# Per-image depthwise filtering, then a selective state-space scan over image pixels

A Trainium2 kernel in raw Bass, and a series of changes to it. Each change is traced through the code, then its result is given.

After per-image statistics and convolution, the filtered images lie in a DRAM scratch tensor and are processed as `NU` = 128 units of `T` = 512 pixels. Each unit has 64 scan steps: four chunks of `NS` = 16 states. For every step the tensor engine broadcasts a B row and a C row into PSUM banks 0 to 3, the scalar engine makes the decay and copies the C row to `csb`, the vector engine forms `drive` and scans into `hst`, GpSimd multiplies by C into `prod`, and the tensor engine sums the products in bank 4 for `y_end` to read. Each compute engine's `emit` walks 64 slots and places its steps by fixed leads and lags; front steps run a half-unit ahead and back steps a half-unit behind, through banks 5 to 7. Counting semaphores such as `q_exp`, `q_scan`, `q_prod` and `q_sum` order the engines, and the rings of `RING` or `DEEP` slots, apart from `drive`, which the vector engine both writes and reads, are reused after a wait on the reader's count.

## The inputs

The reference program's inputs, by name, type and shape:

~~~text
x: float32 [4, 256, 128, 128]
L0_conv_w_conv: float32 [9, 256]
L0_conv_gamma: float32 [9]
L0_conv_beta: float32 [9]
L1_conv_g_norm: float32 [256]
L1_conv_b_norm: float32 [256]
L1_conv_g_norm1: float32 [64]
L1_conv_b_norm1: float32 [64]
L1_conv_W_in: float32 [256, 64]
L1_conv_W_conv: float32 [128, 1, 4]
L1_conv_b_conv: float32 [128]
L1_conv_W_xproj: float32 [36, 128]
L1_conv_W_dt: float32 [128, 4]
L1_conv_b_dt: float32 [128]
L1_conv_A_log: float32 [128, 16]
L1_conv_D_par: float32 [128]
L1_conv_W_outp: float32 [64, 128]
L1_conv_skip_scale: float32 [1]
L1_conv_W_fc1: float32 [256, 64]
L1_conv_b_fc1: float32 [256]
L1_conv_W_fc2: float32 [64, 256]
L1_conv_b_fc2: float32 [64]
L1_conv_W_out: float32 [256, 256]
L1_conv_bn_g: float32 [256]
L1_conv_bn_b: float32 [256]
L1_conv_bn_mean: float32 [256]
L1_conv_bn_var: float32 [256]
~~~

## The kernel

This version passes the check below. Parts that the changes do not touch are left out, as marked.

~~~python
from contextlib import ExitStack
import concourse.bass as bass
from concourse import mybir
F32 = mybir.dt.float32
BF16 = mybir.dt.bfloat16
ALU = mybir.AluOpType
ACT = mybir.ActivationFunctionType
AX = mybir.AxisListType
NB, CH, HH, WW = 4, 256, 128, 128
HW = HH * WW
P = 128
NJ = CH // P
NI = NB * NJ
KK = 9
EPS = 1e-5
DM, DI, NS, KC, RK = 64, 128, 16, 4, 4
T = 512
NU = NB * HW // T
UPB = HW // T
NQ = 2 * NS
PX = 2048
NP = HW // PX
PR = PX // WW
PE_TAPS = (0, 1, 2, 3)
DVE_TAPS = (4, 5, 6, 7, 8)
RING = 4
EXP_LN = "natural_log_exp_and_others"
LEAD_B, LEAD_C, LEAD_EXP, LEAD_CC, LEAD_DRV, LAG = 2, -1, 4, -1, 1, 6
DEEP = 8
ADDED = (2, 6, 10, 14)
F_Z, F_ZC, F_CONV, F_SILU, F_DT, F_DTV, F_E, F_BC = 9, 10, 12, 17, 18, 19, 20, 20
F_W, F_LN, F_REST, F_HI, F_RES, F_MID, F_LO, F_DTU = 21, 22, 22, 21, 22, 23, 24, 24
B_OUTP, B_YMC, B_YSQ, B_YVAR, B_YRSTD, B_YN = 10, 11, 12, 13, 14, 15
B_FC1, B_FC1C, B_GELU, B_FC2, B_XI, B_XK = 24, 25, 29, 31, 32, 33
U_LOADX, U_WOUT, U_FIN, U_RES = 2, 33, 36, 38
U_HAT, U_MEAN, U_CEN, U_SQ, U_VAR, U_RSTD, U_XN, U_SHIFT = 34, 35, 36, 37, 38, 39, 40, 41
def split_slot(slot):
    return slot // (2 * NQ), slot % (2 * NQ)
def build(nc, x, w_conv, gamma, beta, g_norm, b_norm, g_norm1, b_norm1, W_inT, W_cv, b_conv, W_xp, W_xpT, W_dtT,
          b_dt, A_log, D_par, W_outpT, skip, W_fc1T, b_fc1, W_fc2T, b_fc2, W_outT, bn_g, bn_b, bn_m, bn_v, out):
    with ExitStack() as ctx:
        def sb(name, shape, dt=F32):
            return ctx.enter_context(nc.sbuf_tensor(name, shape, dt))
        def sem(name):
            return ctx.enter_context(nc.semaphore(name))
        PS = ctx.enter_context(nc.psum_tensor("PS", [P, 8, 512], F32))
        x1s = nc.dram_tensor("x1_scratch", (NU, P, NJ, T), F32, kind="Internal").ap()
        AW = 4096 + 3 * 8 * T + 6 * T
        XR0, XR1 = 18 * WW, 18 * 130
        arena = sb("arena", [P, AW])
        xa = [arena[:, i * PX:(i + 1) * PX] for i in range(4)]
        xb = [arena[:, i * XR0:(i + 1) * XR0].rearrange("p (r c) -> p r c", c=WW) for i in range(2)]
        o = 2 * XR0
        xh = [arena[:, o + i * XR1:o + (i + 1) * XR1].rearrange("p (r c) -> p r c", c=130) for i in range(2)]
        o += 2 * XR1
        x1t = [arena[:, o + i * PX:o + (i + 1) * PX] for i in range(2)]
        assert o + 2 * PX <= AW
        def ring(k):
            return arena[:, k * RING * T:(k + 1) * RING * T].rearrange("p (r t) -> p r t", t=T)
        drive, csb = [ring(k) for k in range(2)]
        o = 2 * RING * T
        decay, hst, prod = [arena[:, o + k * DEEP * T:o + (k + 1) * DEEP * T].rearrange("p (r t) -> p r t", t=T)
                            for k in range(3)]
        o += 3 * DEEP * T
        xres = arena[:, o:o + 2 * T]
        gel = [arena[:, o + 2 * T:o + 4 * T], arena[:, o + 4 * T:o + 6 * T]]
        assert o + 6 * T <= AW
        ident = sb("ident", [P, P])
        grp8 = sb("grp8", [P, P])
        ones = sb("ones", [P, P])
        mean256 = sb("mean256", [P, P])
        half64 = sb("half64", [P, P])
        sel = sb("sel", [3 * 2 * NS, 2 * NS, P], BF16)
        zrow = sb("zrow", [P, 130])
        wcT = sb("wcT", [P, NJ, KK])
        gam = sb("gam", [P, KK])
        bet = sb("bet", [P, KK])
# ... lines 78 to 82 left out
        wdx = sb("wdx", [P, P])
        wbc = sb("wbc", [P, 3 * 2 * NS])
        wop = sb("wop", [P, DM])
        wsum = sb("wsum", [P, 1])
# ... lines 87 to 94 left out
        c_bf = cols[:, 30:32]
        aneg = sb("aneg", [P, NS])
        keep = sb("keep", [P, NU])
        keepc = sb("keepc", [P, 1])
        pooled = arena[:, 4 * PX:4 * PX + NI * 256].rearrange("p (i w) -> p i w", i=NI)
        bnst = sb("bnst", [P, 32, 6])
        mvt = sb("mvt", [P, 2])
# ... lines 102 to 110 left out
        dgw = sb("dgw", [P, 2, len(PE_TAPS), P])
        init = sb("init", [P, 4 * NS])
        xl = sb("xl", [P, 2 * T])
        xhat = sb("xhat", [P, NJ, T])
# ... lines 115 to 121 left out
        sz = sb("sz", [P, 2, 2 * T])
        dt = sb("dt", [P, 2, 2 * T])
        du = sb("du", [P, 2, 2 * T])
        rlu = sb("rlu", [P, 2 * T])
        vab = sb("vab", [P, 2 * T])
        res3 = sb("res3", [DM, 2 * T])
        spl = sb("spl", [3 * 2 * NS, 2, 2 * T], BF16)
        ytmp = sb("ytmp", [P, T])
        yz = sb("yz", [P, 2, T])
        ymc = sb("ymc", [P, T])
        ysq = sb("ysq", [P, T])
        yrs = ysq
        yn = sb("yn", [P, T])
        wlog = sb("wlog", [P, 2 * T])
        sq = wlog[:, :].rearrange("p (j t) -> p j t", j=NJ)
        wrest = sb("wrest", [P, T])
        s_w = sem("weights_loaded")
        s_cst = sem("constants_made")
        s_za = sem("fill_done")
        s_aload = [sem(f"a_loaded{i}") for i in range(4)]
        s_aused = sem("a_used")
        s_dv = sem("dve_step")
        s_gp = sem("gn_to_pe")
        s_pg = sem("pe_to_gn")
        s_ga = sem("gn_to_act")
        s_ag = sem("act_to_gn")
        s_prep = sem("weights_ready")
        s_an = sem("a_negated")
        s_pp = sem("prep_from_pe")
        s_bload = [sem(f"b_loaded{i}") for i in range(2)]
        s_bused = sem("b_used")
# ... lines 153 to 159 left out
        s_x1free = sem("x1_buffer_free")
        u_free = sem("u_result_buffer_free")
        s_bst = sem("b_step")
        s_coef = sem("coefs_ready")
        s_c = sem("stage_c_start")
        s_mv = sem("statistics_kept")
        s_keep = sem("keep_copied")
        q_b, q_c, q_exp, q_cc = sem("q_B_ready"), sem("q_C_ready"), sem("q_decay_ready"), sem("q_C_copied")
        q_drv, q_scan, q_prod, q_sum = sem("q_drive_ready"), sem("q_scanned"), sem("q_product_ready"), sem("q_summed")
        k_y, k_yz = sem("k_y_read"), sem("k_yz_ready")
        u_xl, u_hat, u_mean, u_cen = sem("u_x_loaded"), sem("u_hat"), sem("u_mean"), sem("u_centred")
        u_sq, u_var, u_rstd, u_xg, u_xn = sem("u_sq"), sem("u_var"), sem("u_rstd"), sem("u_xg"), sem("u_xn")
        u_ln, u_hist = sem("u_lnvar"), sem("u_hist")
        q_add, u_shift, p_w, p_rest, p_dtin = (sem("q_added"), [sem(f"u_shifted{j}") for j in range(NJ)], sem("p_1_plus_e"), sem("p_log_rest"),
                                               sem("p_dt_first_part"))
        u_wout, u_fin, u_res, u_xr, u_out = (sem("u_wout"), sem("u_fin"), sem("u_res"), sem("u_xres_loaded"),
                                             sem("u_stored"))
        p_z, p_zc, p_conv, p_silu = sem("p_z"), sem("p_z_copied"), sem("p_conv"), sem("p_silu")
        p_rl = sem("p_dt_positive")
        p_dt, p_dtv, p_ln, p_e, p_dts, p_u = (sem("p_dt"), sem("p_dt_read"), sem("p_ln"), sem("p_e"), sem("p_dt_sum"),
                                              sem("p_u"))
        p_bc, p_h, p_r, p_m, p_l = sem("p_bc"), sem("p_hi"), sem("p_rest"), sem("p_mid"), sem("p_lo")
        p_op, p_ymc, p_ysq, p_yvar, p_yln, p_yrs, p_yn = [sem(f"p_{n}") for n in
# ... lines 183 to 188 left out
        NW = 27
        block = ctx.enter_context(nc.Block())
        def wait(eng, s, v):
            if isinstance(v, int) and v <= 0:
                return
            eng.wait_ge(s, v)
        def exists(u):
            return not isinstance(u, int) or 0 <= u < NU
        def run(u, slot, step, at, j, c=None):
            home = j * NQ + (at - NQ if step in front_steps else at + NQ)
            du, s = split_slot(home)
            if s == slot and exists(u - du):
                step(u - du, j) if c is None else step(u - du, j, c)
        front_steps = []
        @block.sync
        def _(sp):
# ... lines 205 to 244 left out
            with sp.Fori(0, NB) as b:
                with sp.Fori(0, UPB) as t:
# ... lines 247 to 253 left out
                    sp.wait_ge(u_out, 16 * (u + 1))
                    sp.sem_inc(u_free, 1)
        @block.gpsimd
        def _(pool):
# ... lines 258 to 273 left out
            for r in range(3):
                pool.affine_select(out=sel[:, :, :], in_=sel[:, :, :], compare_op=ALU.not_equal, fill=1.0,
                                   base=-32 * r, pattern=[[-1, 2 * NS], [0, P]], channel_multiplier=1).then_inc(s_za, 1)
                k += 1
                pool.wait_ge(s_za, k)
# ... lines 279 to 281 left out
                    for k in range(NP):
                        pool.wait_ge(s_x1, b * (NJ * NP) + (j * NP + k + 1))
                        pool.dma_start(x1s[bass.ds(b * UPB + k * (PX // T), PX // T), :, j, :].rearrange("u p t -> p u t"),
                                       x1t[k % 2].rearrange("p (u t) -> p u t", t=T)).then_inc(s_st, 16)
                        pool.wait_ge(s_st, b * (16 * NJ * NP) + 16 * (j * NP + k + 1))
                        pool.sem_inc(s_x1free, 1)
            pool.wait_ge(s_coef, 1)
            pool.sem_inc(s_c, 1)
            def keep_flag(u):
                wait(pool, q_prod, u * (2 * NQ))
                pool.sem_inc(s_keep, 1)
                pool.tensor_copy(keepc[:, :], keep[:, bass.ds(u, 1)]).then_inc(s_keep, 1)
                pool.wait_ge(s_keep, 2 * u + 2)
            def product(u, q):
                g = u * (2 * NQ) + q
                n, r = q % NS, q % DEEP
                pool.wait_ge(q_scan, g + 1)
                pool.tensor_tensor(init[:, q:q + 1], hst[:, r, T - 1:T], keepc[:, :], ALU.mult)
                pool.wait_ge(q_cc, g + 1)
                if not (isinstance(u, int) and u == 0 and q < DEEP):
                    pool.wait_ge(q_sum, g - (DEEP - 1))
                pool.tensor_tensor(prod[:, q % DEEP, :], hst[:, r, :], csb[:, q % RING, :], ALU.mult).then_inc(q_prod, 1)
                if n in ADDED:
                    pool.wait_ge(q_prod, g + 1)
                    pool.tensor_tensor(prod[:, q % DEEP, :], prod[:, q % DEEP, :], prod[:, (q - 1) % DEEP, :],
                                       ALU.add).then_inc(q_add, 1)
            def dt_first(u, j, c):
                k = (2 * u + j) * 2 + c + 1
                pool.wait_ge(p_rest, k)
                t = slice(c * T, (c + 1) * T)
                pool.tensor_tensor(rlu[:, t], rlu[:, t], wrest[:, :], ALU.subtract).then_inc(p_dtin, 1)
            def emit(u):
                if not (isinstance(u, int) and not 0 <= u < NU):
                    keep_flag(u)
                for q in range(2 * NQ):
                    if not (isinstance(u, int) and not 0 <= u < NU):
                        product(u, q)
                    for j in range(2):
                        for c in range(2):
                            run(u, q, dt_first, F_REST + c, j, c)
            front_steps.append(dt_first)
            emit(-1)
            emit(0)
            with pool.Fori(1, NU - 1) as u:
                emit(u)
            emit(NU - 1)
        @block.scalar
        def _(act):
            act.wait_ge(s_w, 16 * (NW + 14))
            act.activation(aneg[:, :], aneg[:, :], ACT.Exp).then_inc(s_an, 1)
            def gn_sqrt(n):
                act.wait_ge(s_ga, n)
                act.activation(st[:, 5, :], st[:, 4, :], ACT.Sqrt).then_inc(s_ag, 1)
# ... lines 335 to 340 left out
            with act.Fori(0, NB) as b:
                for j in range(NJ):
                    for k in range(NP):
# ... lines 344 to 348 left out
                        if k == 0:
                            act.activation(xh[0][:, 0, :], zrow[:, :], ACT.Copy)
                        if k == NP - 1:
                            act.activation(xh[1][:, 17, :], zrow[:, :], ACT.Copy)
                        act.sem_inc(s_an, 1)
                        act.activation(xh[k % 2][:, lo:hi, 1:129], xb[k % 2][:, lo:hi, :], ACT.Identity,
# ... lines 355 to 359 left out
            def load_x(u):
                act.dma_start(xl[:, :].rearrange("p (a j t) -> p a j t", a=1, j=NJ),
                              x1s[bass.ds(u, 1)].rearrange("u p j t -> p u j t")).then_inc(u_xl, 16)
            def shift(u, j):
                act.wait_ge(u_xn, u * NJ + (j + 1))
                for c in range(2):
                    own, other = slice(c * DM, c * DM + DM), slice((1 - c) * DM, (1 - c) * DM + DM)
                    act.dma_start(xn[other, j, c, 1:3 + T], xn[own, j, c, 0:2 + T]).then_inc(u_shift[j], 16)
            def norm_sq(u):
                act.wait_ge(u_cen, u + 1)
                act.activation(sq[:, :, :], xhat[:, :, :], ACT.Square).then_inc(u_sq, 1)
            def norm_rstd(u):
                act.wait_ge(u_var, u + 1)
                act.activation(rstd[:, :], PS[:, 7, :], ACT.Ln, bias=c_eps).then_inc(u_ln, 1)
                act.wait_ge(u_ln, u + 1)
                act.activation(rstd[:, :], rstd[:, :], ACT.Exp, scale=-0.5).then_inc(u_rstd, 1)
            def silus(u, j):
                s = 2 * u + j
                wait(act, k_yz, 2 * s - 2)
                for c in range(2):
                    t = slice(c * T, (c + 1) * T)
                    act.wait_ge(p_zc, 2 * s + c + 1)
                    act.activation(sz[:, j, t], sz[:, j, t], ACT.Silu)
                act.wait_ge(p_conv, 2 * s + 2)
                act.activation(xc[:, j, :], PS[:, 5:7, :].rearrange("p a t -> p (a t)"), ACT.Silu,
                               bias=c_bconv).then_inc(p_silu, 1)
                act.preload_act_table_set(EXP_LN)
            def dt_exp(u, j, c):
                t, k = slice(c * T, (c + 1) * T), 2 * (2 * u + j) + c + 1
                act.wait_ge(p_dtv, k)
                act.activation(vab[:, t], vab[:, t], ACT.Exp, bias=c_bdt).then_inc(p_e, 1)
            def dt_log(u, j, c):
                t, k = slice(c * T, (c + 1) * T), 2 * (2 * u + j) + c + 1
                act.wait_ge(p_rest, k)
                act.activation(wlog[:, t], wlog[:, t], ACT.Ln).then_inc(p_ln, 1)
            def bc_hi(u, j, c):
                t, k = slice(c * T, (c + 1) * T), 2 * (2 * u + j) + c + 1
                act.wait_ge(p_bc, k)
                act.activation(spl[:, j, t], PS[0:96, 5 + c, :], ACT.Copy).then_inc(p_h, 1)
            def bc_mid(u, j, c):
                t, k = slice(c * T, (c + 1) * T), 2 * (2 * u + j) + c + 1
                act.wait_ge(p_r, k)
                act.activation(spl[0:64, j, t], res3[:, t], ACT.Copy).then_inc(p_m, 1)
            def y_sq(u, j):
                act.wait_ge(p_ymc, 2 * u + j + 1)
                act.activation(ysq[:, :], ymc[:, :], ACT.Square).then_inc(p_ysq, 1)
            def y_rstd(u, j):
                s = 2 * u + j
                act.wait_ge(p_yvar, s + 1)
                act.activation(yrs[:, :], PS[:, 7, :], ACT.Ln, bias=c_eps).then_inc(p_yln, 1)
                act.wait_ge(p_yln, s + 1)
                act.activation(yrs[:, :], yrs[:, :], ACT.Exp, scale=-0.5).then_inc(p_yrs, 1)
            def gelus(u, j):
                s = 2 * u + j
                act.wait_ge(p_f1, 4 * s + 4)
                act.wait_ge(p_f1c, s + 1)
                for h, c, src in ((0, 0, gel[0][:, 0:T]), (0, 1, PS[:, 6, :]), (1, 0, PS[:, 7, :]), (1, 1, PS[:, 5, :])):
                    ins = act.activation(gel[h][:, c * T:(c + 1) * T], src, ACT.Gelu, bias=c_bf[:, h:h + 1])
                ins.then_inc(p_gel, 1)
                act.preload_act_table_set(EXP_LN)
            def skip_path(u, j):
                s = 2 * u + j
                act.wait_ge(u_xg, NJ * u + j + 1)
                wait(act, p_xi, s - 1)
                act.activation(xk[:, j, :], xhat[:, j, :], ACT.Identity, bias=c_kb[:, j:j + 1],
                               scale=c_skip).then_inc(p_xk, 1)
            def final(u):
                act.wait_ge(u_wout, u + 1)
                act.wait_ge(u_free, u + 1)
                for h in range(2):
                    ins = act.activation(fin[:, h, :], PS[:, 5 + h, :], ACT.Silu, bias=c_shift[:, h:h + 1],
                                         scale=c_scale[:, h:h + 1])
                ins.then_inc(u_fin, 1)
                act.preload_act_table_set(EXP_LN)
            def decays(u, q):
                g = u * (2 * NQ) + q
                n, c, j = q % NS, q // NS % 2, q // NQ
                if n == 0:
                    act.wait_ge(p_u, 2 * (2 * u + j) + c + 1)
                if not (isinstance(u, int) and u == 0 and q < DEEP):
                    act.wait_ge(q_scan, g - (DEEP - 1))
                act.activation(decay[:, q % DEEP, :], dt[:, j, c * T:(c + 1) * T], ACT.Exp,
                               scale=aneg[:, n:n + 1]).then_inc(q_exp, 1)
            def copy_c(u, q):
                g = u * (2 * NQ) + q
                act.wait_ge(q_c, g + 1)
                if not (isinstance(u, int) and u == 0 and q < RING):
                    act.wait_ge(q_prod, g - (RING - 1))
                act.activation(csb[:, q % RING, :], PS[:, 2 + q % 2, :], ACT.Copy).then_inc(q_cc, 1)
            front_steps.extend([silus, dt_exp, dt_log, bc_hi, bc_mid])
            def emit(u):
                for slot in range(2 * NQ):
                    for step, lead in ((decays, LEAD_EXP), (copy_c, LEAD_CC)):
                        du, q = split_slot(slot + lead)
                        if exists(u + du):
                            step(u + du, q)
                    for step, at, du in ((load_x, U_LOADX, 1), (norm_sq, U_SQ, 1), (norm_rstd, U_RSTD, 1),
                                         (final, U_FIN, -1)):
                        if slot == at and exists(u + du):
                            step(u + du)
                    for j in range(2):
                        if slot == U_SHIFT + j and exists(u + 1):
                            shift(u + 1, j)
                        for c in range(2):
                            run(u, slot, dt_exp, F_E + c, j, c)
                            run(u, slot, dt_log, F_LN + c, j, c)
                            run(u, slot, bc_hi, F_HI + c, j, c)
                            run(u, slot, bc_mid, F_MID + c, j, c)
                        run(u, slot, silus, F_SILU, j)
                        run(u, slot, y_sq, B_YSQ, j)
                        run(u, slot, y_rstd, B_YRSTD, j)
                        run(u, slot, gelus, B_GELU, j)
                        if slot == j * NQ + B_XK - NQ:
                            if exists(u):
                                skip_path(u, j)
            emit(-1)
            emit(0)
            with act.Fori(1, NU - 1) as u:
                emit(u)
            emit(NU - 1)
            emit(NU)
        @block.tensor
        def _(pe):
            pe.wait_ge(s_cst, 4)
            pe.wait_ge(s_w, 16 * (NW + 14))
            pe.matmul(PS[:, 4, 0:P], wxp[:, :], wdt[:, :], start=True, stop=True)
            for h in range(2):
                for c in range(2):
# ... lines 488 to 491 left out
            def gn_pe(n):
                pe.wait_ge(s_gp, n)
                pe.matmul(PS[:, 0, 0:NI], grp8[:, :], st[:, 0, :], start=True, stop=True).then_inc(s_pg, 1)
                pe.wait_ge(s_gp, n + 1)
                pe.matmul(PS[:, 1, 0:NI], grp8[:, :], st[:, 3, :], start=True, stop=True).then_inc(s_pg, 1)
            gn_pe(1)
            pe.wait_ge(s_gp, 3)
            for b in range(NB):
                for h in range(2):
                    for j in range(NJ):
                        i = b * 2 + h
                        ins = pe.matmul(PS[:, 2, i * KK:(i + 1) * KK],
                                        pooled[:, b * NJ + j, h * P:(h + 1) * P], wcT[:, j, :],
                                        start=(i == 0 and j == 0), stop=(j == NJ - 1), skip_group_check=True)
            ins.then_inc(s_pg, 1)
            pe.wait_ge(s_gp, 4)
# ... lines 508 to 531 left out
            W = [PS[:, 5, :], PS[:, 6, :]]
            V = PS[:, 7, :]
            def norm_mean(u):
                pe.wait_ge(u_hat, u + 1)
                wait(pe, p_xi, 2 * u - 2)
                pe.matmul(V, mean256[:, :], xhat[:, 0, :], start=True, stop=False)
                pe.matmul(V, mean256[:, :], xhat[:, 1, :], start=False, stop=True).then_inc(u_mean, 1)
            def norm_var(u):
                pe.wait_ge(u_sq, u + 1)
                pe.matmul(V, mean256[:, :], sq[:, 0, :], start=True, stop=False)
                pe.matmul(V, mean256[:, :], sq[:, 1, :], start=False, stop=True).then_inc(u_var, 1)
            def proj_z(u, j, c):
                pe.wait_ge(u_xn, NJ * u + j + 1)
                if c == 0 and j == 0:
                    wait(pe, u_fin, u - 1)
                elif c == 0:
                    wait(pe, p_gel, 2 * u - 1)
                pe.matmul(W[c], win[c * DM:(c + 1) * DM, DI:], xn[c * DM:(c + 1) * DM, j, c, 3:],
                          start=True, stop=True).then_inc(p_z, 1)
            def conv(u, j, c, k):
                s = 2 * u + j
                if k == 0:
                    pe.wait_ge(p_zc, 2 * s + c + 1)
                    pe.wait_ge(u_shift[j], 32 * (u + 1))
                ins = pe.matmul(W[c], wconv[:, c, k, :], xn[:, j, c, 2 * k + 1:2 * k + 1 + T],
                                start=(k == 0), stop=(k == 1))
                if k == 1:
                    ins.then_inc(p_conv, 1)
            def proj_dt(u, j, c):
                pe.wait_ge(p_silu, 2 * u + j + 1)
                pe.matmul(W[c], wdx[:, :], xc[:, j, c * T:(c + 1) * T], start=True, stop=True).then_inc(p_dt, 1)
            def proj_bc(u, j, c):
                pe.wait_ge(p_dtv, 2 * (2 * u + j) + c + 1)
                pe.matmul(PS[0:96, 5 + c, :], wbc[:, :], xc[:, j, c * T:(c + 1) * T],
                          start=True, stop=True).then_inc(p_bc, 1)
            def out_proj(u, j):
                s = 2 * u + j
                pe.wait_ge(k_yz, 2 * s + 2)
                wait(pe, p_xi, s)
                if j == 0 and exists(u + 1) and not (isinstance(u, int) and u == NU - 1):
                    pe.wait_ge(u_ln, u + 2)
                for c in range(2):
                    ins = pe.matmul(PS[c * DM:(c + 1) * DM, 7, :], wop[:, :], yz[:, c, :], start=True, stop=True)
                ins.then_inc(p_op, 1)
            def y_var(u, j):
                pe.wait_ge(p_ysq, 2 * u + j + 1)
                pe.matmul(V, half64[:, :], ysq[:, :], start=True, stop=True).then_inc(p_yvar, 1)
            def fc1(u, j, i):
# ... lines 580 to 583 left out
                if i < 2:
# ... lines 585 to 588 left out
                    if j == 0:
                        wait(pe, u_fin, u)
                if i == 3:
                    pe.wait_ge(p_f1c, s + 1)
                pe.matmul(PS[:, bank, :], wfc1[c * DM:(c + 1) * DM, h * P:(h + 1) * P], yn[c * DM:(c + 1) * DM, :],
                          start=True, stop=True).then_inc(p_f1, 1)
            def s_is_front(u, j):
                return not (isinstance(u, int) and u == NU - 1)
            def fc2(u, j):
                pe.wait_ge(p_gel, 2 * u + j + 1)
                for h in range(2):
                    for c in range(2):
                        ins = pe.matmul(PS[c * DM:(c + 1) * DM, 7, :], wfc2[:, h, :], gel[h][:, c * T:(c + 1) * T],
                                        start=(h == 0), stop=(h == 1))
                ins.then_inc(p_f2, 1)
            def w_out(u, h):
                pe.wait_ge(p_xi, 2 * u + 2)
                for j in range(NJ):
                    ins = pe.matmul(W[h], wout[:, j, h * P:(h + 1) * P], xi[:, j, :],
                                    start=(j == 0), stop=(j == NJ - 1))
                if h == 1:
                    ins.then_inc(u_wout, 1)
            def bcast(u, q, bank, row, count, copied):
                g = u * (2 * NQ) + q
                n, c, j = q % NS, q // NS % 2, q // NQ
                if n == 0:
                    pe.wait_ge(p_l, 2 * (2 * u + j) + c + 1)
                if not (isinstance(u, int) and u == 0 and q < 2):
                    pe.wait_ge(copied, g - 1)
                pe.matmul(PS[:, bank + q % 2, :], sel[:, row + n, :], spl[:, j, c * T:(c + 1) * T],
                          start=True, stop=True).then_inc(count, 1)
            def total(u, q):
                n, c, j = q % NS, q // NS % 2, q // NQ
# ... lines 622 to 624 left out
                if n in ADDED:
                    pe.wait_ge(q_add, chunk * len(ADDED) + ADDED.index(n) + 1)
                else:
                    pe.wait_ge(q_prod, u * (2 * NQ) + q + 1)
                if n == 0:
                    wait(pe, k_y, chunk)
                pe.matmul(PS[:, 4, :], ident[:, :], prod[:, q % DEEP, :], start=(n == 0),
                          stop=(n == NS - 1), skip_group_check=True).then_inc(q_sum, 2 if n in ADDED else 1)
            front_steps.extend([proj_z, conv, proj_dt, proj_bc])
            conv_k = [lambda u, j, c, k=k: conv(u, j, c, k) for k in range(2)]
            fc1_i = [lambda u, j, i=i: fc1(u, j, i) for i in range(4)]
            front_steps.extend(conv_k)
            def emit(u):
                for slot in range(2 * NQ):
                    du, q = split_slot(slot + LEAD_B)
                    if exists(u + du):
                        bcast(u + du, q, 0, 0, q_b, q_drv)
                    du, q = split_slot(slot + LEAD_C)
                    if exists(u + du):
                        bcast(u + du, q, 2, NS, q_c, q_cc)
                    if slot == U_MEAN and exists(u + 1):
                        norm_mean(u + 1)
                    if slot == U_VAR and exists(u + 1):
                        norm_var(u + 1)
                    for h in range(2):
                        if slot == U_WOUT + h and exists(u - 1):
                            w_out(u - 1, h)
                    for j in range(2):
                        run(u, slot, out_proj, B_OUTP, j)
                        run(u, slot, y_var, B_YVAR, j)
                        for c in range(2):
                            run(u, slot, proj_z, F_Z + c, j, c)
                            for k in range(2):
                                run(u, slot, conv_k[k], F_CONV + 2 * c + k, j, c)
                            run(u, slot, proj_dt, F_DT + c, j, c)
                            run(u, slot, proj_bc, F_BC + c, j, c)
                        for i in range(4):
                            run(u, slot, fc1_i[i], B_FC1 + i, j)
                        run(u, slot, fc2, B_FC2, j)
                    du, q = split_slot(slot - LAG)
                    if exists(u + du):
                        total(u + du, q)
# ... lines 667 to 673 left out
        def _(dve):
            steps = [0]
            def link(ins):
                steps[0] += 1
                ins.then_inc(s_dv, 1)
                dve.wait_ge(s_dv, steps[0])
# ... lines 680 to 785 left out
                def link_b(ins):
                    done[0] += 1
                    ins.then_inc(s_dv, 1)
                    dve.wait_ge(s_dv, b * per + (base + done[0]))
# ... lines 790 to 827 left out
            dve.sem_inc(u_res, 1)
            dve.sem_inc(u_free, 1)
            def norm_hat(u):
                dve.wait_ge(u_xl, (u + 1) * 16)
                wait(dve, p_xk, 2 * u)
                for j in range(NJ):
                    ins = dve.tensor_scalar(xhat[:, j, :], xl[:, j * T:(j + 1) * T],
                                            coefU[:, bass.ds(u, 1), j:j + 1].rearrange("p a k -> p (a k)"),
                                            coefU[:, bass.ds(u, 1), 2 + j:3 + j].rearrange("p a k -> p (a k)"),
                                            ALU.mult, ALU.add)
                ins.then_inc(u_hat, 1)
            def norm_centre(u):
                dve.wait_ge(u_mean, u + 1)
                for j in range(NJ):
                    ins = dve.tensor_tensor(xhat[:, j, :], xhat[:, j, :], PS[:, 7, :], ALU.subtract)
                ins.then_inc(u_cen, 1)
            def norm_out(u, j):
                own = [xn[c * DM:(c + 1) * DM, j, c, :] for c in range(2)]
                if not (isinstance(u, int) and u == 0):
                    dve.wait_ge(u_shift[j], 32 * u)
                    dve.sem_inc(u_hist, 1)
                    for c in range(2):
                        ins = dve.tensor_scalar(own[c][:, 0:3], own[c][:, T:T + 3],
                                                keep[c * DM:(c + 1) * DM, bass.ds(u - 1, 1)], None, ALU.mult)
                    ins.then_inc(u_hist, 1)
                    dve.wait_ge(u_hist, 2 * (NJ * (u - 1) + j + 1))
                dve.wait_ge(u_rstd, u + 1)
                dve.scalar_tensor_tensor(out=xhat[:, j, :], in0=xhat[:, j, :], scalar=c_gn[:, j:j + 1],
                                         in1=rstd[:, :], op0=ALU.mult, op1=ALU.mult).then_inc(u_xg, 1)
                dve.wait_ge(u_xg, NJ * u + j + 1)
                for c in range(2):
                    ins = dve.tensor_scalar(own[c][:, 3:], xhat[c * DM:(c + 1) * DM, j, :],
                                            c_bn[c * DM:(c + 1) * DM, j:j + 1], None, ALU.add)
                ins.then_inc(u_xn, 1)
            def count(u, j, c):
                return 2 * (2 * u + j) + c + 1
            def z_copy(u, j, c):
                dve.wait_ge(p_z, count(u, j, c))
                dve.tensor_copy(sz[:, j, c * T:(c + 1) * T], PS[:, 5 + c, :]).then_inc(p_zc, 1)
            def dt_read(u, j, c):
                t = slice(c * T, (c + 1) * T)
                dve.wait_ge(p_dt, count(u, j, c))
                dve.tensor_scalar(rlu[:, t], PS[:, 5 + c, :], c_bdt, 0.0, ALU.add, ALU.max).then_inc(p_rl, 1)
                dve.wait_ge(p_rl, count(u, j, c))
                dve.scalar_tensor_tensor(out=vab[:, t], in0=rlu[:, t], scalar=-2.0, in1=PS[:, 5 + c, :],
                                         op0=ALU.mult, op1=ALU.add).then_inc(p_dtv, 1)
            def dt_rest(u, j, c):
                t = slice(c * T, (c + 1) * T)
                dve.wait_ge(p_e, count(u, j, c))
                dve.tensor_scalar(wlog[:, t], vab[:, t], 1.0, None, ALU.add).then_inc(p_w, 1)
                dve.wait_ge(p_w, count(u, j, c))
                wait(dve, p_dtin, count(u, j, c) - 1)
                dve.scalar_tensor_tensor(out=wrest[:, :], in0=wlog[:, t], scalar=-1.0, in1=vab[:, t],
                                         op0=ALU.add, op1=ALU.subtract).then_inc(p_rest, 1)
            def dt_sum(u, j, c):
                t = slice(c * T, (c + 1) * T)
                dve.wait_ge(p_ln, count(u, j, c))
                dve.wait_ge(p_dtin, count(u, j, c))
                dve.tensor_tensor(dt[:, j, t], wlog[:, t], rlu[:, t], ALU.add).then_inc(p_dts, 1)
                dve.wait_ge(p_dts, count(u, j, c))
                dve.tensor_tensor(du[:, j, t], dt[:, j, t], xc[:, j, t], ALU.mult).then_inc(p_u, 1)
            def bc_rest(u, j, c):
                t = slice(c * T, (c + 1) * T)
                dve.wait_ge(p_h, count(u, j, c))
                dve.tensor_tensor(res3[:, t], PS[0:64, 5 + c, :], spl[0:64, j, t], ALU.subtract).then_inc(p_r, 1)
            def bc_low(u, j, c):
                t = slice(c * T, (c + 1) * T)
                dve.wait_ge(p_m, count(u, j, c))
                dve.tensor_tensor(spl[0:32, j, t], res3[0:32, t], spl[0:32, j, t], ALU.subtract).then_inc(p_l, 1)
            def y_copy(u, j):
                dve.wait_ge(p_op, 2 * u + j + 1)
                dve.tensor_copy(ymc[:, :], PS[:, 7, :]).then_inc(p_ymc, 1)
            def y_norm(u, j):
                dve.wait_ge(p_yrs, 2 * u + j + 1)
                dve.tensor_tensor(yn[:, :], ymc[:, :], yrs[:, :], ALU.mult).then_inc(p_yn, 1)
            def fc1_copy(u, j):
                dve.wait_ge(p_f1, 4 * (2 * u + j) + 1)
                dve.tensor_copy(gel[0][:, 0:T], PS[:, 5, :]).then_inc(p_f1c, 1)
            def mix_in(u, j):
                s = 2 * u + j
                dve.wait_ge(p_f2, s + 1)
                dve.wait_ge(p_xk, s + 1)
                dve.tensor_tensor(xi[:, j, :], PS[:, 7, :], xk[:, j, :], ALU.add).then_inc(p_xi, 1)
            def result(u):
                dve.wait_ge(u_fin, u + 1)
                dve.wait_ge(u_xr, (u + 1) * 16)
                fo = fin[:, :, :].rearrange("p j t -> p (j t)")
                dve.tensor_tensor(fo, xres, fo, ALU.add).then_inc(u_res, 1)
            def drive_q(u, q):
                c, j = q // NS % 2, q // NQ
                dve.wait_ge(q_b, u * (2 * NQ) + q + 1)
                dve.tensor_tensor(drive[:, q % RING, :], du[:, j, c * T:(c + 1) * T], PS[:, q % 2, :],
                                  ALU.mult).then_inc(q_drv, 1)
            def scan_q(u, q):
                g = u * (2 * NQ) + q
                dve.wait_ge(q_drv, g + 1)
                dve.wait_ge(q_exp, g + 1)
                if not (isinstance(u, int) and u == 0 and q < DEEP):
                    dve.wait_ge(q_prod, g - (DEEP - 1))
                dve.tensor_tensor_scan(hst[:, q % DEEP, :], decay[:, q % DEEP, :], drive[:, q % RING, :],
                                       init[:, q:q + 1], ALU.mult, ALU.add).then_inc(q_scan, 1)
            def y_end(u, j, c):
                s = 2 * u + j
                dve.wait_ge(q_sum, s * NQ + (c + 1) * NS)
                dve.scalar_tensor_tensor(out=ytmp[:, :], in0=xc[:, j, c * T:(c + 1) * T], scalar=c_D,
                                         in1=PS[:, 4, :], op0=ALU.mult, op1=ALU.add).then_inc(k_y, 1)
                dve.wait_ge(k_y, s * 2 + (c + 1))
                wait(dve, p_op, s)
                dve.tensor_tensor(yz[:, c, :], ytmp[:, :], sz[:, j, c * T:(c + 1) * T], ALU.mult).then_inc(k_yz, 1)
            front_steps.extend([z_copy, dt_read, dt_rest, dt_sum, bc_rest, bc_low])
            def emit(u):
                for slot in range(2 * NQ):
                    du_, q = split_slot(slot + LEAD_DRV)
                    if exists(u + du_):
                        drive_q(u + du_, q)
                    if exists(u):
                        scan_q(u, slot)
                    for c in range(4):
                        du_, q = split_slot(NS * (c + 1) + LAG)
                        if slot == q and exists(u - du_):
                            y_end(u - du_, c // 2, c % 2)
                    if slot == U_HAT and exists(u + 1):
                        norm_hat(u + 1)
                    if slot == U_CEN and exists(u + 1):
                        norm_centre(u + 1)
                    for j in range(NJ):
                        if slot == U_XN + j and exists(u + 1):
                            norm_out(u + 1, j)
                    if slot == U_RES and exists(u - 1):
                        result(u - 1)
                    for j in range(2):
                        run(u, slot, y_copy, B_YMC, j)
                        run(u, slot, y_norm, B_YN, j)
                        run(u, slot, fc1_copy, B_FC1C, j)
                        run(u, slot, mix_in, B_XI, j)
                        for c in range(2):
                            run(u, slot, z_copy, F_ZC + c, j, c)
                            run(u, slot, dt_read, F_DTV + c, j, c)
                            run(u, slot, dt_rest, F_W + c, j, c)
                            run(u, slot, bc_rest, F_RES + c, j, c)
                            run(u, slot, bc_low, F_LO + c, j, c)
                            run(u, slot, dt_sum, F_DTU + c, j, c)
            emit(-1)
            emit(0)
# ... lines 972 to 975 left out
def kernel(**inputs):
# ... lines 977 to 993 left out
    for name, a in arranged:
        a = _np.ascontiguousarray(a)
        arrays[f"in_{name}"] = a
        args.append(nc.dram_tensor(f"in_{name}", a.shape, _mybir.dt.from_np(a.dtype), kind="ExternalInput").ap())
    args.append(nc.dram_tensor("out_y", (NB, CH, HH, WW), _mybir.dt.float32, kind="ExternalOutput").ap())
# ... lines 999 to 1002 left out
~~~

## The check

Each version is built for the chip and then run in the instruction-level simulator with its race detector on. The run must end, and the outputs must be finite and agree with the reference within bounds. A version can fail by a data race (a PSUM bank conflict among them), a semaphore race, a deadlock, NaN or inf, wrong values, a read of memory that it has not written, or a refusal by the build. The simulator fills memory that was never written with NaN and refuses most reads of bytes that still belong to an earlier tile.

## Change 1, to the kernel above

~~~diff
--- before.py
+++ after.py
@@ -25,15 +25,15 @@
 DVE_TAPS = (4, 5, 6, 7, 8)
 RING = 4
 EXP_LN = "natural_log_exp_and_others"
-LEAD_B, LEAD_C, LEAD_EXP, LEAD_CC, LEAD_DRV, LAG = 2, -1, 4, -1, 1, 6
+LEAD_B, LEAD_C, LEAD_EXP, LEAD_CC, LEAD_DRV, LAG = 2, 5, 5, 4, 1, 4
 DEEP = 8
-ADDED = (2, 6, 10, 14)
-F_Z, F_ZC, F_CONV, F_SILU, F_DT, F_DTV, F_E, F_BC = 9, 10, 12, 17, 18, 19, 20, 20
-F_W, F_LN, F_REST, F_HI, F_RES, F_MID, F_LO, F_DTU = 21, 22, 22, 21, 22, 23, 24, 24
-B_OUTP, B_YMC, B_YSQ, B_YVAR, B_YRSTD, B_YN = 10, 11, 12, 13, 14, 15
-B_FC1, B_FC1C, B_GELU, B_FC2, B_XI, B_XK = 24, 25, 29, 31, 32, 33
-U_LOADX, U_WOUT, U_FIN, U_RES = 2, 33, 36, 38
-U_HAT, U_MEAN, U_CEN, U_SQ, U_VAR, U_RSTD, U_XN, U_SHIFT = 34, 35, 36, 37, 38, 39, 40, 41
+ADDED = (1, 5, 9, 13)
+F_Z, F_ZC, F_CONV, F_SILU, F_DT, F_DTV, F_E, F_BC = 9, 10, 12, 16, 19, 20, 21, 21
+F_W, F_LN, F_REST, F_HI, F_RES, F_MID, F_LO, F_DTU = 22, 23, 23, 22, 23, 24, 25, 25
+B_OUTP, B_YMC, B_YSQ, B_YVAR, B_YRSTD, B_YN = 8, 9, 10, 11, 12, 13
+B_FC1, B_FC1C, B_GELU, B_FC2, B_XI, B_XK = 25, 26, 29, 32, 33, 34
+U_LOADX, U_WOUT, U_FIN, U_RES = 3, 34, 37, 39
+U_HAT, U_MEAN, U_CEN, U_SQ, U_VAR, U_RSTD, U_XN, U_SHIFT = 35, 36, 37, 38, 38, 39, 40, 41
 def split_slot(slot):
     return slot // (2 * NQ), slot % (2 * NQ)
 def build(nc, x, w_conv, gamma, beta, g_norm, b_norm, g_norm1, b_norm1, W_inT, W_cv, b_conv, W_xp, W_xpT, W_dtT,
@@ -57,9 +57,9 @@
         assert o + 2 * PX <= AW
         def ring(k):
             return arena[:, k * RING * T:(k + 1) * RING * T].rearrange("p (r t) -> p r t", t=T)
-        drive, csb = [ring(k) for k in range(2)]
+        drive, hst = [ring(k) for k in range(2)]
         o = 2 * RING * T
-        decay, hst, prod = [arena[:, o + k * DEEP * T:o + (k + 1) * DEEP * T].rearrange("p (r t) -> p r t", t=T)
+        decay, csb, prod = [arena[:, o + k * DEEP * T:o + (k + 1) * DEEP * T].rearrange("p (r t) -> p r t", t=T)
                             for k in range(3)]
         o += 3 * DEEP * T
         xres = arena[:, o:o + 2 * T]
@@ -294,13 +294,13 @@
                 pool.wait_ge(s_keep, 2 * u + 2)
             def product(u, q):
                 g = u * (2 * NQ) + q
-                n, r = q % NS, q % DEEP
+                n, r = q % NS, q % RING
                 pool.wait_ge(q_scan, g + 1)
                 pool.tensor_tensor(init[:, q:q + 1], hst[:, r, T - 1:T], keepc[:, :], ALU.mult)
                 pool.wait_ge(q_cc, g + 1)
                 if not (isinstance(u, int) and u == 0 and q < DEEP):
                     pool.wait_ge(q_sum, g - (DEEP - 1))
-                pool.tensor_tensor(prod[:, q % DEEP, :], hst[:, r, :], csb[:, q % RING, :], ALU.mult).then_inc(q_prod, 1)
+                pool.tensor_tensor(prod[:, q % DEEP, :], hst[:, r, :], csb[:, q % DEEP, :], ALU.mult).then_inc(q_prod, 1)
                 if n in ADDED:
                     pool.wait_ge(q_prod, g + 1)
                     pool.tensor_tensor(prod[:, q % DEEP, :], prod[:, q % DEEP, :], prod[:, (q - 1) % DEEP, :],
@@ -443,9 +443,9 @@
             def copy_c(u, q):
                 g = u * (2 * NQ) + q
                 act.wait_ge(q_c, g + 1)
-                if not (isinstance(u, int) and u == 0 and q < RING):
-                    act.wait_ge(q_prod, g - (RING - 1))
-                act.activation(csb[:, q % RING, :], PS[:, 2 + q % 2, :], ACT.Copy).then_inc(q_cc, 1)
+                if not (isinstance(u, int) and u == 0 and q < DEEP):
+                    act.wait_ge(q_prod, g - (DEEP - 1))
+                act.activation(csb[:, q % DEEP, :], PS[:, 2 + q % 2, :], ACT.Copy).then_inc(q_cc, 1)
             front_steps.extend([silus, dt_exp, dt_log, bc_hi, bc_mid])
             def emit(u):
                 for slot in range(2 * NQ):
@@ -922,9 +922,9 @@
                 g = u * (2 * NQ) + q
                 dve.wait_ge(q_drv, g + 1)
                 dve.wait_ge(q_exp, g + 1)
-                if not (isinstance(u, int) and u == 0 and q < DEEP):
-                    dve.wait_ge(q_prod, g - (DEEP - 1))
-                dve.tensor_tensor_scan(hst[:, q % DEEP, :], decay[:, q % DEEP, :], drive[:, q % RING, :],
+                if not (isinstance(u, int) and u == 0 and q < RING):
+                    dve.wait_ge(q_prod, g - (RING - 1))
+                dve.tensor_tensor_scan(hst[:, q % RING, :], decay[:, q % DEEP, :], drive[:, q % RING, :],
                                        init[:, q:q + 1], ALU.mult, ALU.add).then_inc(q_scan, 1)
             def y_end(u, j, c):
                 s = 2 * u + j
@@ -937,15 +937,15 @@
             front_steps.extend([z_copy, dt_read, dt_rest, dt_sum, bc_rest, bc_low])
             def emit(u):
                 for slot in range(2 * NQ):
+                    for c in range(4):
+                        du_, q = split_slot(NS * (c + 1) + LAG)
+                        if slot == q and exists(u - du_):
+                            y_end(u - du_, c // 2, c % 2)
                     du_, q = split_slot(slot + LEAD_DRV)
                     if exists(u + du_):
                         drive_q(u + du_, q)
                     if exists(u):
                         scan_q(u, slot)
-                    for c in range(4):
-                        du_, q = split_slot(NS * (c + 1) + LAG)
-                        if slot == q and exists(u - du_):
-                            y_end(u - du_, c // 2, c % 2)
                     if slot == U_HAT and exists(u + 1):
                         norm_hat(u + 1)
                     if slot == U_CEN and exists(u + 1):
~~~

The change swaps the depths of the `hst` and `csb` rings, retimes the schedule, moves `ADDED` to (1, 5, 9, 13) and issues `y_end` earlier in each slot. Two things are to be checked: whether `total` still waits on `k_y` and restarts the sum in PSUM bank 4 at every chunk, and whether `scan_q` overwrites an `hst` slot only after `product` has read it.

For `n in ADDED`, `product` adds step n - 1's product to step n's, and `total` counts `.then_inc(q_sum, 2 if n in ADDED else 1)`. `y_end` waits for `s * NQ + (c + 1) * NS`, 16 counts per chunk: four matmuls of 2 and eight of 1, so the step before each member of `ADDED` issues none. With (1, 5, 9, 13) step 0 is silent. The `k_y` wait and `start=(n == 0)` both hang on step 0, so neither takes effect, and each chunk opens at step 1 with `start=False`.

Scan g writes `hst` slot `q % RING` after `q_prod` reaches g - 3, the count left by product g - 4, the slot's last reader. That place holds.

The Trainium skill's PSUM page states that a matmul without the first flag adds where the written bit is set. Chunk 0 leaves the bits of bank 4's 512 columns set, and vector reads do not clear them. Chunk 1 therefore adds onto chunk 0's sum, and every later chunk onto all sums before it. `y_end` reads those running totals, and the outputs are wrong.

Verdict: it gives wrong values.

Result: the version gave wrong values.

~~~text
output 0 (4, 256, 128, 128): relative error 3.169e-01 (under 2e-2 is asked for); farthest at (3, 30, 71, 51): 36.359657287597656 for 1.139550805091858
~~~

## Change 2, to the kernel above

~~~diff
--- before.py
+++ after.py
@@ -28,12 +28,12 @@
 LEAD_B, LEAD_C, LEAD_EXP, LEAD_CC, LEAD_DRV, LAG = 2, -1, 4, -1, 1, 6
 DEEP = 8
 ADDED = (2, 6, 10, 14)
-F_Z, F_ZC, F_CONV, F_SILU, F_DT, F_DTV, F_E, F_BC = 9, 10, 12, 17, 18, 19, 20, 20
-F_W, F_LN, F_REST, F_HI, F_RES, F_MID, F_LO, F_DTU = 21, 22, 22, 21, 22, 23, 24, 24
+F_Z, F_ZC, F_CONV, F_SILU, F_DT, F_DTV, F_E, F_BC = 11, 12, 13, 17, 20, 21, 22, 22
+F_W, F_LN, F_REST, F_HI, F_RES, F_MID, F_LO, F_DTU = 23, 24, 22, 23, 24, 25, 26, 26
 B_OUTP, B_YMC, B_YSQ, B_YVAR, B_YRSTD, B_YN = 10, 11, 12, 13, 14, 15
-B_FC1, B_FC1C, B_GELU, B_FC2, B_XI, B_XK = 24, 25, 29, 31, 32, 33
-U_LOADX, U_WOUT, U_FIN, U_RES = 2, 33, 36, 38
-U_HAT, U_MEAN, U_CEN, U_SQ, U_VAR, U_RSTD, U_XN, U_SHIFT = 34, 35, 36, 37, 38, 39, 40, 41
+B_FC1, B_FC1C, B_GELU, B_FC2, B_XI, B_XK = 25, 26, 29, 32, 33, 34
+U_LOADX, U_WOUT, U_FIN, U_RES = 3, 34, 37, 39
+U_HAT, U_MEAN, U_CEN, U_SQ, U_VAR, U_RSTD, U_XN, U_SHIFT = 35, 36, 37, 38, 39, 40, 41, 42
 def split_slot(slot):
     return slot // (2 * NQ), slot % (2 * NQ)
 def build(nc, x, w_conv, gamma, beta, g_norm, b_norm, g_norm1, b_norm1, W_inT, W_cv, b_conv, W_xp, W_xpT, W_dtT,
@@ -134,7 +134,7 @@
         yn = sb("yn", [P, T])
         wlog = sb("wlog", [P, 2 * T])
         sq = wlog[:, :].rearrange("p (j t) -> p j t", j=NJ)
-        wrest = sb("wrest", [P, T])
+        wrest = sb("wrest", [P, 2 * T])
         s_w = sem("weights_loaded")
         s_cst = sem("constants_made")
         s_za = sem("fill_done")
@@ -309,7 +309,7 @@
                 k = (2 * u + j) * 2 + c + 1
                 pool.wait_ge(p_rest, k)
                 t = slice(c * T, (c + 1) * T)
-                pool.tensor_tensor(rlu[:, t], rlu[:, t], wrest[:, :], ALU.subtract).then_inc(p_dtin, 1)
+                pool.tensor_tensor(rlu[:, t], rlu[:, t], wrest[:, t], ALU.subtract).then_inc(p_dtin, 1)
             def emit(u):
                 if not (isinstance(u, int) and not 0 <= u < NU):
                     keep_flag(u)
@@ -434,11 +434,11 @@
             def decays(u, q):
                 g = u * (2 * NQ) + q
                 n, c, j = q % NS, q // NS % 2, q // NQ
-                if n == 0:
-                    act.wait_ge(p_u, 2 * (2 * u + j) + c + 1)
-                if not (isinstance(u, int) and u == 0 and q < DEEP):
-                    act.wait_ge(q_scan, g - (DEEP - 1))
-                act.activation(decay[:, q % DEEP, :], dt[:, j, c * T:(c + 1) * T], ACT.Exp,
+                if q % NQ == 0:
+                    act.wait_ge(p_u, 2 * (2 * u + j) + 2)
+                if not (isinstance(u, int) and u == 0 and q < RING):
+                    act.wait_ge(q_scan, g - (RING - 1))
+                act.activation(decay[:, q % RING, :], dt[:, j, c * T:(c + 1) * T], ACT.Exp,
                                scale=aneg[:, n:n + 1]).then_inc(q_exp, 1)
             def copy_c(u, q):
                 g = u * (2 * NQ) + q
@@ -469,7 +469,7 @@
                         run(u, slot, y_sq, B_YSQ, j)
                         run(u, slot, y_rstd, B_YRSTD, j)
                         run(u, slot, gelus, B_GELU, j)
-                        if slot == j * NQ + B_XK - NQ:
+                        if slot == j * NQ + 1:
                             if exists(u):
                                 skip_path(u, j)
             emit(-1)
@@ -876,8 +876,8 @@
                 dve.wait_ge(p_e, count(u, j, c))
                 dve.tensor_scalar(wlog[:, t], vab[:, t], 1.0, None, ALU.add).then_inc(p_w, 1)
                 dve.wait_ge(p_w, count(u, j, c))
-                wait(dve, p_dtin, count(u, j, c) - 1)
-                dve.scalar_tensor_tensor(out=wrest[:, :], in0=wlog[:, t], scalar=-1.0, in1=vab[:, t],
+                wait(dve, p_dtin, count(u, j, c) - 2)
+                dve.scalar_tensor_tensor(out=wrest[:, t], in0=wlog[:, t], scalar=-1.0, in1=vab[:, t],
                                          op0=ALU.add, op1=ALU.subtract).then_inc(p_rest, 1)
             def dt_sum(u, j, c):
                 t = slice(c * T, (c + 1) * T)
~~~

The change retimes the front and back steps, gives `wrest` two halves and has `decays` write a ring of `RING` slots. Two things are to be checked: whether `scan_q` reads each decay from the `decay` slot that `decays` wrote, and whether `dt_first`, placed at `F_REST` = 22, can wait for `dt_rest` at `F_W` = 23 without a cycle of waits.

`decays` writes `decay[:, q % RING, :]`, slots 0 to 3, while `scan_q`, outside the diff, reads `decay[:, q % DEEP, :]`. For q % 8 from 0 to 3 the indices agree. For 4 to 7 the scan reads slots 4 to 7, arena columns 6144 to 8191, which `decays` never writes. `xh` covered columns 4608 to 9287, so they hold leftovers of the convolution stage. `q_exp` counts steps, not slots, and lets the scan pass. Eight of the 16 states in every chunk are scanned with these numbers as decays.

For j = 1, c = 0, `dt_first` stands in GpSimd slot 22 behind product 22, and `dt_rest` in vector slot 23 behind scan 23. Product 22 needs `copy_c` of step 22, behind decay 27, which waits for scan 23. Scan 23 needs `q_prod` 16, given by products 0 to 15. `dt_rest` then needs `p_e` from scalar slot 22, behind decay 26 and so scan 22. No wait leads back to `dt_first`, so the run ends, with wrong states.

Verdict: it gives wrong values.

Result: the version gave wrong values.

~~~text
output 0 (4, 256, 128, 128): relative error 2.781e-01 (under 2e-2 is asked for); farthest at (1, 30, 118, 96): 37.168128967285156 for -0.4246695339679718
~~~

## Change 3, to the kernel above

~~~diff
--- before.py
+++ after.py
@@ -25,15 +25,15 @@
 DVE_TAPS = (4, 5, 6, 7, 8)
 RING = 4
 EXP_LN = "natural_log_exp_and_others"
-LEAD_B, LEAD_C, LEAD_EXP, LEAD_CC, LEAD_DRV, LAG = 2, -1, 4, -1, 1, 6
+LEAD_B, LEAD_C, LEAD_EXP, LEAD_CC, LEAD_DRV, LAG = 2, 3, 3, 2, 1, 4
 DEEP = 8
 ADDED = (2, 6, 10, 14)
-F_Z, F_ZC, F_CONV, F_SILU, F_DT, F_DTV, F_E, F_BC = 9, 10, 12, 17, 18, 19, 20, 20
-F_W, F_LN, F_REST, F_HI, F_RES, F_MID, F_LO, F_DTU = 21, 22, 22, 21, 22, 23, 24, 24
-B_OUTP, B_YMC, B_YSQ, B_YVAR, B_YRSTD, B_YN = 10, 11, 12, 13, 14, 15
-B_FC1, B_FC1C, B_GELU, B_FC2, B_XI, B_XK = 24, 25, 29, 31, 32, 33
-U_LOADX, U_WOUT, U_FIN, U_RES = 2, 33, 36, 38
-U_HAT, U_MEAN, U_CEN, U_SQ, U_VAR, U_RSTD, U_XN, U_SHIFT = 34, 35, 36, 37, 38, 39, 40, 41
+F_Z, F_ZC, F_CONV, F_SILU, F_DT, F_DTV, F_E, F_BC = 9, 10, 12, 16, 19, 20, 21, 21
+F_W, F_LN, F_REST, F_HI, F_RES, F_MID, F_LO, F_DTU = 22, 23, 23, 22, 23, 24, 25, 25
+B_OUTP, B_YMC, B_YSQ, B_YVAR, B_YRSTD, B_YN = 8, 9, 10, 11, 12, 13
+B_FC1, B_FC1C, B_GELU, B_FC2, B_XI, B_XK = 25, 26, 29, 32, 33, 34
+U_LOADX, U_WOUT, U_FIN, U_RES = 3, 34, 37, 39
+U_HAT, U_MEAN, U_CEN, U_SQ, U_VAR, U_RSTD, U_XN, U_SHIFT = 35, 36, 37, 38, 38, 39, 40, 41
 def split_slot(slot):
     return slot // (2 * NQ), slot % (2 * NQ)
 def build(nc, x, w_conv, gamma, beta, g_norm, b_norm, g_norm1, b_norm1, W_inT, W_cv, b_conv, W_xp, W_xpT, W_dtT,
@@ -57,9 +57,9 @@
         assert o + 2 * PX <= AW
         def ring(k):
             return arena[:, k * RING * T:(k + 1) * RING * T].rearrange("p (r t) -> p r t", t=T)
-        drive, csb = [ring(k) for k in range(2)]
+        drive, hst = [ring(k) for k in range(2)]
         o = 2 * RING * T
-        decay, hst, prod = [arena[:, o + k * DEEP * T:o + (k + 1) * DEEP * T].rearrange("p (r t) -> p r t", t=T)
+        decay, csb, prod = [arena[:, o + k * DEEP * T:o + (k + 1) * DEEP * T].rearrange("p (r t) -> p r t", t=T)
                             for k in range(3)]
         o += 3 * DEEP * T
         xres = arena[:, o:o + 2 * T]
@@ -294,13 +294,13 @@
                 pool.wait_ge(s_keep, 2 * u + 2)
             def product(u, q):
                 g = u * (2 * NQ) + q
-                n, r = q % NS, q % DEEP
+                n, r = q % NS, q % RING
                 pool.wait_ge(q_scan, g + 1)
                 pool.tensor_tensor(init[:, q:q + 1], hst[:, r, T - 1:T], keepc[:, :], ALU.mult)
                 pool.wait_ge(q_cc, g + 1)
                 if not (isinstance(u, int) and u == 0 and q < DEEP):
                     pool.wait_ge(q_sum, g - (DEEP - 1))
-                pool.tensor_tensor(prod[:, q % DEEP, :], hst[:, r, :], csb[:, q % RING, :], ALU.mult).then_inc(q_prod, 1)
+                pool.tensor_tensor(prod[:, q % DEEP, :], hst[:, r, :], csb[:, q % DEEP, :], ALU.mult).then_inc(q_prod, 1)
                 if n in ADDED:
                     pool.wait_ge(q_prod, g + 1)
                     pool.tensor_tensor(prod[:, q % DEEP, :], prod[:, q % DEEP, :], prod[:, (q - 1) % DEEP, :],
@@ -434,11 +434,11 @@
             def decays(u, q):
                 g = u * (2 * NQ) + q
                 n, c, j = q % NS, q // NS % 2, q // NQ
-                if n == 0:
-                    act.wait_ge(p_u, 2 * (2 * u + j) + c + 1)
-                if not (isinstance(u, int) and u == 0 and q < DEEP):
-                    act.wait_ge(q_scan, g - (DEEP - 1))
-                act.activation(decay[:, q % DEEP, :], dt[:, j, c * T:(c + 1) * T], ACT.Exp,
+                if q % NQ == 0:
+                    act.wait_ge(p_u, 2 * (2 * u + j) + 2)
+                if not (isinstance(u, int) and u == 0 and q < RING):
+                    act.wait_ge(q_scan, g - (RING - 1))
+                act.activation(decay[:, q % RING, :], dt[:, j, c * T:(c + 1) * T], ACT.Exp,
                                scale=aneg[:, n:n + 1]).then_inc(q_exp, 1)
             def copy_c(u, q):
                 g = u * (2 * NQ) + q
@@ -922,9 +922,9 @@
                 g = u * (2 * NQ) + q
                 dve.wait_ge(q_drv, g + 1)
                 dve.wait_ge(q_exp, g + 1)
-                if not (isinstance(u, int) and u == 0 and q < DEEP):
-                    dve.wait_ge(q_prod, g - (DEEP - 1))
-                dve.tensor_tensor_scan(hst[:, q % DEEP, :], decay[:, q % DEEP, :], drive[:, q % RING, :],
+                if not (isinstance(u, int) and u == 0 and q < RING):
+                    dve.wait_ge(q_prod, g - (RING - 1))
+                dve.tensor_tensor_scan(hst[:, q % RING, :], decay[:, q % DEEP, :], drive[:, q % RING, :],
                                        init[:, q:q + 1], ALU.mult, ALU.add).then_inc(q_scan, 1)
             def y_end(u, j, c):
                 s = 2 * u + j
~~~

The change retimes the schedule, swaps the declared depths of `hst` and `csb`, and has `decays` write a ring of `RING` slots. Two things are to be checked: whether `product` reads each C row from the `csb` slot that `copy_c` filled, and whether `scan_q` reads each decay from the `decay` slot that `decays` wrote.

`copy_c` is outside the diff and writes `csb[:, q % RING, :]`, slots 0 to 3. `product` now reads `csb[:, q % DEEP, :]`. For q % 8 from 0 to 3 the two agree. For 4 to 7 `product` reads slots 4 to 7, arena columns 10240 to 12287, while the row it wants lies four slots lower. Those columns are inside `x1t`, 9288 to 13383, so they hold results of the earlier stage.

`decays` writes `decay[:, q % RING, :]` and `scan_q` reads `decay[:, q % DEEP, :]`. Slots 4 to 7 are columns 6144 to 8191, inside the earlier `xh`, 4608 to 9287, and no decay is ever placed there.

Both faults strike at step 4 of unit 0. The decay fault comes first, because `product` waits for `q_scan` g + 1 = 5 and so runs after scan 4. Neither `q_exp` nor `q_cc` stops a reader, since they count steps and not slots. Half of the 16 states in each chunk get a stale decay and a stale C row, and the outputs are wrong.

Verdict: it gives wrong values.

Result: the version gave wrong values.

~~~text
output 0 (4, 256, 128, 128): relative error 3.022e-01 (under 2e-2 is asked for); farthest at (1, 30, 33, 23): 43.07334899902344 for 5.551893711090088
~~~

## Change 4, to the kernel above

~~~diff
--- before.py
+++ after.py
@@ -134,7 +134,7 @@
         yn = sb("yn", [P, T])
         wlog = sb("wlog", [P, 2 * T])
         sq = wlog[:, :].rearrange("p (j t) -> p j t", j=NJ)
-        wrest = sb("wrest", [P, T])
+        wrest = sb("wrest", [P, 2 * T])
         s_w = sem("weights_loaded")
         s_cst = sem("constants_made")
         s_za = sem("fill_done")
@@ -309,7 +309,7 @@
                 k = (2 * u + j) * 2 + c + 1
                 pool.wait_ge(p_rest, k)
                 t = slice(c * T, (c + 1) * T)
-                pool.tensor_tensor(rlu[:, t], rlu[:, t], wrest[:, :], ALU.subtract).then_inc(p_dtin, 1)
+                pool.tensor_tensor(rlu[:, t], rlu[:, t], wrest[:, t], ALU.subtract).then_inc(p_dtin, 1)
             def emit(u):
                 if not (isinstance(u, int) and not 0 <= u < NU):
                     keep_flag(u)
@@ -876,8 +876,8 @@
                 dve.wait_ge(p_e, count(u, j, c))
                 dve.tensor_scalar(wlog[:, t], vab[:, t], 1.0, None, ALU.add).then_inc(p_w, 1)
                 dve.wait_ge(p_w, count(u, j, c))
-                wait(dve, p_dtin, count(u, j, c) - 1)
-                dve.scalar_tensor_tensor(out=wrest[:, :], in0=wlog[:, t], scalar=-1.0, in1=vab[:, t],
+                wait(dve, p_dtin, count(u, j, c) - 2)
+                dve.scalar_tensor_tensor(out=wrest[:, t], in0=wlog[:, t], scalar=-1.0, in1=vab[:, t],
                                          op0=ALU.add, op1=ALU.subtract).then_inc(p_rest, 1)
             def dt_sum(u, j, c):
                 t = slice(c * T, (c + 1) * T)
~~~

The change doubles `wrest` to one half per chunk and relaxes the `p_dtin` wait in `dt_rest` by one count. Two things are to be checked: whether the wait for `count(u, j, c) - 2` covers the last read of the half that `dt_rest` overwrites, and whether `dt_first` reads the half that `dt_rest` wrote for the same `p_rest` count.

`count(u, j, c)` is 2(2u + j) + c + 1, so it rises by 1 from chunk to chunk: odd counts use columns 0 to 511 of `wrest`, even counts columns 512 to 1023. The half that `dt_rest` of count k overwrites was last written at k - 2, and its reader is `dt_first` with that same count. That read's completion brings `p_dtin` to k - 2, which is exactly what `wait(dve, p_dtin, count(u, j, c) - 2)` asks. For counts 1 and 2 the value is -1 or 0, `wait` returns, and the half has no earlier reader. The read of count k - 1 may still be in flight, but it uses the other half.

`dt_first` computes k as `(2 * u + j) * 2 + c + 1`, the same number, and both functions slice with `slice(c * T, (c + 1) * T)`. The vector queue is strict FIFO, as the Trainium skill's PSUM page says, so `p_rest` at k means `dt_rest` of count k has written that half. Its next writer, count k + 2, waits for `p_dtin` k, which this very read posts. The half therefore stays unchanged while GpSimd reads it.

Verdict: it passes the check.

Result: the version passed the check.
